# A change to a kernel

A Trainium2 kernel in raw Bass. Each change is traced through the code before it is run; then its result is given, and at the end why.

## The inputs

From the reference program:

~~~python
kernel_name = 'mk_gnn_ffn_d2_gnn_r8_d41df2'
~~~

The reference program's inputs, by name, type and shape:

~~~text
x: float32 [6250, 256]
src: int32 [100000]
dst: int32 [100000]
edge_weight: float32 [100000]
L0_gnn_W0: float32 [256, 256]
L0_gnn_as0: float32 [4, 64]
L0_gnn_ad0: float32 [4, 64]
L0_gnn_b0: float32 [256]
L0_gnn_W1: float32 [256, 256]
L0_gnn_as1: float32 [4, 64]
L0_gnn_ad1: float32 [4, 64]
L0_gnn_b1: float32 [256]
L0_gnn_W2: float32 [256, 256]
L0_gnn_as2: float32 [4, 64]
L0_gnn_ad2: float32 [4, 64]
L0_gnn_b2: float32 [256]
L0_ffn_Wr: float32 [256, 8]
L0_ffn_W1s: float32 [256, 1024]
L0_ffn_b1s: float32 [1024]
L0_ffn_W2s: float32 [1024, 256]
L0_ffn_b2s: float32 [256]
L0_ffn_W1p: float32 [8, 256, 1024]
L0_ffn_b1p: float32 [8, 1024]
L0_ffn_W2p: float32 [8, 1024, 256]
L0_ffn_b2p: float32 [8, 256]
L1_gnn_W1: float32 [256, 256]
L1_gnn_b1: float32 [256]
L1_gnn_W2: float32 [256, 256]
L1_gnn_b2: float32 [256]
L1_ffn_sW1: float32 [256, 256]
L1_ffn_sb1: float32 [256]
L1_ffn_sW2: float32 [256, 128]
L1_ffn_sb2: float32 [128]
L1_ffn_sW3: float32 [128, 256]
L1_ffn_sb3: float32 [256]
L1_ffn_eW1: float32 [4, 256, 128]
L1_ffn_eb1: float32 [4, 128]
L1_ffn_eW2: float32 [4, 128, 64]
L1_ffn_eb2: float32 [4, 64]
L1_ffn_eW3: float32 [4, 64, 256]
L1_ffn_eb3: float32 [4, 256]
L1_ffn_gW: float32 [256, 4]
L1_ffn_gb: float32 [4]
~~~

## The kernel

This version passes the check below. Parts that the changes do not touch are left out, as marked.

~~~python
from contextlib import ExitStack
import numpy as np
import concourse.bass as bass
from concourse import mybir
F32 = mybir.dt.float32
I32 = mybir.dt.int32
U32 = mybir.dt.uint32
BF16 = mybir.dt.bfloat16
ALU = mybir.AluOpType
ACT = mybir.ActivationFunctionType
AX = mybir.AxisListType
P = 128
D = 256
NN = 6250
NE = 100000
NT = -(-NN // P)
NP = NT * P
EC = -(-NE // P)
EP = EC * P
H = 4
# ... lines 21 to 30 left out
GB = W * GP
NG = -(-EC // GB)
# ... lines 33 to 38 left out
SLOTS = 2 * GB
# ... lines 40 to 44 left out
AW = D + 2 * H
HB = H * GB
TB = NG * GB
UT = 7
NB = NT // UT
CH = UT * P // 2
assert UT * NB == NT and CH <= 512
E0, F0 = 8, 1024
E1 = 4
FILL = 13
GS = 2 * P
SHG = -(-NP // GS)
MAXG = SHG + 2 * NP // GS + E0
# ... lines 58 to 63 left out
class Stage(ExitStack):
    def __init__(self, kit):
        super().__init__()
        self.kit, self.sems = kit, []
    def sb(self, name, shape, dt=F32):
        self.kit.n += 1
        return self.enter_context(self.kit.nc.sbuf_tensor(f"{name}_{self.kit.n}", shape, dt))
    def ps(self, name, shape, dt=F32):
        self.kit.n += 1
        n = int(np.prod(shape[1:]))
        whole = self.enter_context(self.kit.nc.psum_tensor(f"{name}_{self.kit.n}", [P, -(-n // 512) * 512], dt))
# ... lines 75 to 79 left out
    def sem(self, name):
        self.kit.n += 1
        if not self.sems:
            self.callback(self.zero_sems)
        s = self.kit.nc.alloc_semaphore(f"{name}_{self.kit.n}")
        self.sems.append(s)
        return s
    def pool_sem(self, name):
        self.kit.n += 1
        return self.kit.nc.alloc_semaphore(f"{name}_{self.kit.n}")
# ... lines 90 to 93 left out
            def _(pool):
                for s in self.sems:
                    pool.sem_clear(s)
        for s in self.sems:
            nc.release_semaphore(s)
class Chain:
    def __init__(self, eng, sem):
        self.eng, self.sem, self.n = eng, sem, 0
    def link(self, ins):
        self.n += 1
        ins.then_inc(self.sem, 1)
        self.eng.wait_ge(self.sem, self.n)
def ds(start, size=1):
    return bass.ds(start, size)
def constants(nc, kit, c):
    with kit.stage() as st:
        zeroed = st.sem("zeroed")
        made = st.sem("made")
        counted = st.sem("counted")
# ... lines 113 to 115 left out
            def _(pool):
                nc.gpsimd.memset(c.ident[:, :], 0.0).then_inc(zeroed, 1)
                nc.gpsimd.memset(c.ones[:, :], 1.0).then_inc(made, 1)
                pool.wait_ge(zeroed, 1)
                nc.gpsimd.affine_select(out=c.ident[:, :], in_=c.ident[:, :], compare_op=ALU.not_equal,
                                        fill=1.0, base=0, pattern=[[-1, P]], channel_multiplier=1
                                        ).then_inc(made, 1)
                nc.gpsimd.iota(iota_i[:, :], pattern=[[1, P + 1]], base=0, channel_multiplier=0
                               ).then_inc(counted, 1)
            @block.vector
            def _(dve):
                dve.wait_ge(counted, 1)
                nc.vector.tensor_copy(c.iota[:, :], iota_i[:, :]).then_inc(made, 1)
def step_tables(nc, kit, c, a):
    with kit.stage() as st:
        sb, ps, sem = st.sb, st.ps, st.sem
# ... lines 132 to 161 left out
        zsp = sb("zsp", [P, EC * 8])
# ... lines 163 to 171 left out
        loaded = sem("loaded")
        dve_own = sem("dve_own")
        numbered = sem("numbered")
        table = sem("table")
        filled = sem("filled")
        counted = sem("counted")
        summed = sem("summed")
        chosen = sem("chosen")
        fetched = st.pool_sem("fetched")
# ... lines 181 to 188 left out
        answered = st.pool_sem("answered")
        with nc.Block() as block:
            @block.sync
            def _(sp):
                sp.dma_start(dst_i[:, :], a["dst"][1:1 + EP].rearrange("(p j) -> p j", p=P)).then_inc(loaded, 16)
                sp.dma_start(prev_i[:, :], a["dst"][0:EP].rearrange("(p j) -> p j", p=P)).then_inc(loaded, 16)
                sp.dma_start(next_i[:, :], a["dst"][2:2 + EP].rearrange("(p j) -> p j", p=P)).then_inc(loaded, 16)
                e = a["dst"][1:1 + EP].rearrange("(t q) -> t q", q=P)
                sp.dma_start(c.t_dst[0:EC, :], e).then_inc(table, 16)
                sp.dma_start(last_i[:, :], e[:, P - 1:P].rearrange("t o -> o t"), allow_slow_non_contiguous=True
                             ).then_inc(ends_in, 16)
                sp.wait_ge(numbered, 2)
                sp.dma_start(c.t_dst[EC:TROWS, :], c.far_i[0:TROWS - EC, :]).then_inc(table, 16)
                sp.wait_ge(cleared, 2)
                full, tail = ROWC * P * P, ROWR * P
                for rows, of in ((rows_i, a["src"]), (rows_w, a["edge_weight"])):
                    sp.dma_start(rows[:, 0:ROWC, :], of[0:full].rearrange("(k p q) -> p k q", p=P, q=P)
                                 ).then_inc(lined, 16)
                    sp.dma_start(rows[0:ROWR, ROWC, :], of[full:full + tail].rearrange("(p q) -> p q", q=P)
                                 ).then_inc(lined, 16)
                sp.wait_ge(numbered, 3)
                sp.dma_start(c.spread.rearrange("(p j) c -> p (j c)", p=P), zsp[:, 0:EC * H]).then_inc(filled, 16)
                width = FILL * D
# ... lines 212 to 221 stand in the diff
                nc.gpsimd.iota(c.far_i[:, :], pattern=[[0, P]], base=FAR, channel_multiplier=0).then_inc(numbered, 1)
                nc.gpsimd.memset(zsp[:, :], 0.0).then_inc(numbered, 1)
                pool.wait_ge(asked, 1)
                pool.wait_ge(table, 2 * 16)
                pool.indirect_dma_start(found_i[:, :], None, c.t_dst,
                                        bass.IndirectOffsetOnAxis(ap=sought_i[:, 0:1], axis=0)).then_inc(answered, 16)
                pool.wait_ge(chosen, 1)
                for k in range(GC):
                    at = bass.IndirectOffsetOnAxis(ap=te_i[:, k:k + 1], axis=0)
                    pool.indirect_dma_start(rows_d[:, k, :], None, c.t_dst, at).then_inc(fetched, 16)
            @block.vector
            def _(dve):
# ... lines 234 to 239 left out
                dve.wait_ge(numbered, 2)
# ... lines 241 to 248 left out
                dve.wait_ge(loaded, 48)
# ... lines 250 to 339 left out
            def _(act):
                act.wait_ge(ends_put, 1)
                for j in range(2):
                    nc.scalar.activation(c.last[:, j * (EC // 2):(j + 1) * (EC // 2)], plast[:, j, 0:EC // 2], ACT.Copy
                                         ).then_inc(ends_kept, 1)
# ... lines 345 to 369 left out
    return pool.indirect_dma_start(c.spread, bass.IndirectOffsetOnAxis(ap=c.first_edge[:, t:t + 1], axis=0),
                                   c.logit[:, t, H:2 * H], None, bounds_check=EP - 1, oob_is_err=False)
def norm_stage(nc, kit, c, a, X, add, outs, want, route=None):
    project, turn = want == "project", want != "rows"
    with kit.stage() as st:
        sb, ps, sem = st.sb, st.ps, st.sem
        xin = sb("xin", [P, 2 * UT, D]) if add == "input" else None
        xs = sb("xs", [P, UT, D]) if turn else None
        stats = sb("stats", [P, UT, 6])
        mv = sb("mv", [P, UT, 2])
        rstd, std = sb("rstd", [P, UT, 1]), sb("std", [P, UT, 1])
        eps = sb("eps", [P, 1])
        varied = sem("varied")
        rooted = sem("rooted")
        pT = [ps(f"pT{k}", [P, 2, P]) for k in range(2)] if turn else None
        loaded = st.pool_sem("loaded")
        read = sem("read")
        own = sem("own")
        summed = sem("summed")
        normed = sem("normed")
# ... lines 390 to 392 left out
        stored = sem("stored")
        passed = [sem(f"passed{k}") for k in range(4)]
# ... lines 395 to 404 left out
        with nc.Block() as block:
            if project:
                @block.gpsimd
                def _(pool):
                    def scatter(i):
                        for k in range(UT):
                            pool.wait_ge(hkept, i * UT + (k + 1 + UT))
                            first_terms(pool, c, i * UT + k).then_inc(spread, 16)
# ... lines 413 to 425 left out
                def _(pool):
                    with pool.Fori(0, NB) as i:
                        pool.wait_ge(read, i + 1)
                        pool.sem_inc(passed[3], 1)
                        pool.dma_start(xin[:, ds((i & 1) * UT, UT), :], a["x"][ds(i * (UT * P), UT * P), :].rearrange(
                            "(k p) d -> p k d", p=P)).then_inc(loaded, 16)
                        pool.wait_ge(loaded, (i + 1) * 16)
                        pool.sem_inc(passed[3], 1)
            if want in ("rows", "both"):
                @block.sync
                def _(sp):
                    with sp.Fori(0, NB) as i:
                        if want == "rows":
                            sp.wait_ge(normed, (i + 1) * UT)
                        else:
                            sp.wait_ge(rowed, i + 2)
                        sp.dma_start(outs["rows"][ds(i * (UT * P), UT * P), :].rearrange("(k p) d -> p k d", p=P),
                                     outs["rows_sb"][:, ds(i * UT, UT), :]).then_inc(stored, 16)
                    sp.wait_ge(stored, 16 * NB)
            elif project:
                @block.sync
                def _(sp):
                    for k in range(UT):
                        sp.sem_inc(hstored[k], 16)
                    with sp.Fori(0, NB) as i:
                        for k in range(UT):
                            sp.wait_ge(hkept, i * UT + (k + 1 + UT))
                            r = ds((i * UT + k) * P, P)
                            sp.dma_start(outs["rows"][r, :], hs[:, k, 0:RW]).then_inc(hstored[k], 16)
                    for k in range(UT):
                        sp.wait_ge(hstored[k], 16 * NB + 16)
            @block.vector
            def _(dve):
# ... lines 459 to 461 left out
                with dve.Fori(0, NB) as i:
                    o = i * 3
                    tiles = ds(i * UT, UT)
# ... lines 465 to 593 left out
def block_tables(nc, kit, c, a):
    L = len(c.wps)
    with kit.stage() as st:
        sb, ps, sem = st.sb, st.ps, st.sem
        far = sb("far", [2, TB * P - EP])
        none = sb("none", [H, TB * P - EP])
        cut = sb("cut", [1, 2, NG, 1])
# ... lines 601 to 603 left out
        filled, stored, cuts, loaded = sem("filled"), sem("stored"), sem("cuts"), sem("loaded")
# ... lines 605 to 608 left out
        pa = ps("pa", [P, L, 2, 2 * H])
        w_loaded = [sem(f"w_loaded{l}") for l in range(L)]
        clear, w_turned, w_kept, prod, done = sem("clear"), sem("w_turned"), sem("w_kept"), sem("prod"), sem("done")
# ... lines 612 to 620 left out
        own, asked, placed, shifted = sem("own"), sem("asked"), sem("placed"), sem("shifted")
# ... lines 622 to 659 left out
            def _(pool):
                for i in range(NB):
                    pool.wait_ge(asked, i + 1)
                    for t in range(i * UT, (i + 1) * UT):
                        pool.indirect_dma_start(found_i[:, t, :], None, c.t_dst,
                                                bass.IndirectOffsetOnAxis(ap=block_i[:, t:t + 1], axis=0)
                                                ).then_inc(answered[i], 16)
# ... lines 667 to 741 left out
def attention_pass(nc, kit, c, table, accs):
    OWN = -(-EC * H // AW)
    with kit.stage() as st:
        sb, ps, sem = st.sb, st.ps, st.sem
        rows = sb("rows", [P, SLOTS, AW])
        hot = [sb(f"hot{j}", [P, 2, P]) for j in range(2)]
        ix = sb("ix", [P, 2, GB], I32)
        zero = sb("zero", [1, AW], BF16)
        terms = sb("terms", [P, H, GB])
        x, up, top = sb("x", [HB, P]), sb("up", [HB, P]), sb("top", [HB, P])
# ... lines 752 to 755 left out
        run = sb("run", [1, 2, 2, HB])
# ... lines 757 to 772 left out
        link = sem("link")
        re_read, filled, wrote, got = sem("re_read"), sem("filled"), sem("wrote"), sem("got")
        at_end, rows_in, rows_out, brought = sem("at_end"), sem("rows_in"), sem("rows_out"), sem("brought")
# ... lines 776 to 779 left out
        own = free[:, 0:EC * H].rearrange("p (j h) -> p j h", h=H)
# ... lines 781 to 786 left out
        passed = [sem(f"passed{k}") for k in range(4)]
        LINKS = 13
# ... lines 789 to 796 left out
            def _(sp):
                sp.dma_start(own, c.spread.rearrange("(p j) c -> p j c", p=P)).then_inc(re_read, 16)
                sp.wait_ge(filled, 1)
                sp.dma_start(c.d_rows[:, 0:EP].rearrange("h (p j) -> p h j", p=P), node).then_inc(wrote, 16)
                sp.wait_ge(wrote, 16)
                for h in range(H):
                    sp.dma_start(c.dT[h * GB:(h + 1) * GB, :, :],
                                 c.d_rows[h, :].rearrange("(m b q) -> b m q", b=GB, q=P)).then_inc(got, 16)
                with sp.Fori(0, NG // 2) as i:
                    for h in range(2):
                        m = i * 2 + h
                        sp.wait_ge(carried, m + 1)
                        sp.dma_start(run[0:1, h, :, :], c.pass_d[ds(m), :, :]).then_inc(run_in[h], 16)
# ... lines 810 to 1051 left out
def edge_pass(nc, kit, c, table, accs):
    with kit.stage() as st:
        sb, ps, sem = st.sb, st.ps, st.sem
        rows = sb("rows", [P, SLOTS, D])
        hot = [sb(f"hot{j}", [P, 2, P]) for j in range(2)]
        ix = sb("ix", [P, 2, GB], I32)
        zero = sb("zero", [1, D], BF16)
# ... lines 1059 to 1063 left out
        saved, added = sem("saved"), sem("added")
# ... lines 1065 to 1072 left out
        passed = [sem(f"passed{k}") for k in range(4)]
# ... lines 1074 to 1077 left out
        with nc.Block() as block:
# ... lines 1079 to 1154 left out
            def _(act):
                with act.Fori(0, NG) as m:
                    low, high = tiles_of(act, m)
                    act.wait_ge(saved, m + 1)
                    with act.Fori(low, high) as n:
                        u = m + n
                        act.wait_ge(summed, u + 1)
                        nc.scalar.activation(accs[:, ds(n), 0:D].rearrange("p o d -> p (o d)"),
                                             acc[:, ds(u & 1), 0:D].rearrange("p o d -> p (o d)"), ACT.Copy
                                             ).then_inc(kept, 1)
            @block.tensor
            def _(pe):
# ... lines 1167 to 1170 left out
                with pe.Fori(0, NG // 2) as i:
                    for h in range(2):
                        m = i * 2 + h
                        tiles = tiles_of(pe, m)
# ... lines 1175 to 1196 left out
def attention_end(nc, kit, c, table, accs, outs):
    project = "sbuf" not in outs
    with kit.stage() as st:
        sb, ps, sem = st.sb, st.ps, st.sem
# ... lines 1201 to 1209 left out
        loaded = [sem(f"loaded{i}") for i in range(NB)]
        stored = [sem(f"stored{k}") for k in range(UT)]
        own, fin_made, turned = sem("own"), sem("fin_made"), sem("turned")
# ... lines 1213 to 1215 left out
        passed = [sem(f"passed{k}") for k in range(4)]
        def ring2(k):
            return UT + max(k - 1, 0)
        with nc.Block() as block:
            if project:
                @block.gpsimd
                def _(pool):
                    for t in range(NT):
                        pool.wait_ge(hkept, t + 1 + UT)
                        first_terms(pool, c, t).then_inc(spread, 16)
                    pool.wait_ge(spread, 16 * NT)
            @block.vector
            def _(dve):
# ... lines 1229 to 1249 left out
                for i in range(NB):
                    o = i * 3 + links
                    tiles = slice(i * UT, (i + 1) * UT)
# ... lines 1253 to 1263 left out
                    for k in range(UT):
                        t = slice(i * UT + k, i * UT + k + 1)
                        bias = c.gbias[:, :].rearrange("p (o d) -> p o d", o=1)
# ... lines 1267 to 1273 left out
                def _(sp):
                    for i in range(NB):
                        sp.dma_start(own_row[:, i * UT:(i + 1) * UT, :], table[i * (UT * P):(i + 1) * (UT * P), 0:D]
                                     .rearrange("(k p) d -> p k d", p=P)).then_inc(loaded[i], 16)
                    for i in range(NB):
                        sp.wait_ge(loaded[i], 16)
                @block.scalar
                def _(act):
                    act.wait_ge(differed, 1)
                    nc.scalar.activation(part[:, :, :, :], gone[:, :, :, :], ACT.Exp).then_inc(exped, 1)
# ... lines 1284 to 1342 left out
def mix_end(nc, kit, c, acc, table, outs):
    with kit.stage() as st:
        sb, ps, sem = st.sb, st.ps, st.sem
# ... lines 1346 to 1352 left out
        prod, hkept, made, squared = sem("prod"), sem("hkept"), sem("made"), sem("squared")
# ... lines 1354 to 1356 left out
            def _(sp):
                for i in range(NB):
                    sp.dma_start(outs["sbuf"][:, i * UT:(i + 1) * UT, :],
                                 table[i * UT * P:(i + 1) * UT * P, :].rearrange("(k p) d -> p k d", p=P)
                                 ).then_inc(emb_in, 16)
                    sp.wait_ge(emb_in, (i + 1) * 16)
# ... lines 1363 to 1424 left out
def router(nc, kit, c, pG, E, gbias, at_f, w1, w2, gate):
    with kit.stage() as st:
        sb, ps, sem = st.sb, st.ps, st.sem
# ... lines 1428 to 1434 left out
        own, asked, given = sem("own"), sem("asked"), sem("given")
        with nc.Block() as block:
            @block.vector
            def _(dve):
# ... lines 1439 to 1475 left out
                iota = c.iota[:, 0:E].rearrange("p (o e) -> p o e", o=1).to_broadcast([P, NT, E])
# ... lines 1477 to 1483 left out
            def _(act):
                act.wait_ge(asked, 1)
                nc.scalar.activation(ex[:, :, :], ex[:, :, :], ACT.Exp).then_inc(given, 1)
                act.wait_ge(asked, 2)
                nc.scalar.activation(dd[:, :, :], dd[:, :, :], ACT.Exp).then_inc(given, 1)
                if gbias is not None:
                    act.wait_ge(asked, 3)
                    nc.scalar.activation(w2[:, :, :], w2[:, :, :], ACT.Exp).then_inc(given, 1)
def assign_slots(nc, kit, c, pick, slot_i, group_i):
    with kit.stage() as st:
        sb, ps, sem = st.sb, st.ps, st.sem
        row_i, row = sb("row_i", [P, 1], I32), sb("row", [P, 1])
        before = sb("before", [P, P])
# ... lines 1497 to 1502 left out
        zero = sb("zero", [P, E0])
        first = sb("first", [P, E0 + 2])
        base = sb("base", [P, 1, E0])
# ... lines 1506 to 1508 left out
        numbered, own, ready, summed = sem("numbered"), sem("own"), sem("ready"), sem("summed")
        with nc.Block() as block:
            @block.gpsimd
            def _(pool):
                nc.gpsimd.iota(row_i[:, :], pattern=[[0, 1]], base=0, channel_multiplier=1).then_inc(numbered, 1)
            @block.tensor
            def _(pe):
                pe.wait_ge(ready, 1)
                nc.tensor.matmul(pre[:, :], before[:, :], tot[:, :], start=True, stop=True)
                nc.tensor.matmul(cnt[:, :], c.ones[:, :], tot[:, :], start=True, stop=True).then_inc(summed, 1)
            @block.vector
            def _(dve):
                v = nc.vector
                ch = Chain(dve, own)
                iota = c.iota[:, 0:E0].rearrange("p (o e) -> p o e", o=1).to_broadcast([P, NT, E0])
# ... lines 1524 to 1535 left out
                dve.wait_ge(numbered, 1)
                ch.link(v.tensor_copy(row[:, :], row_i[:, :]))
                v.tensor_scalar(before[:, :], c.iota[:, 0:P], row[:, :], None, ALU.is_gt).then_inc(ready, 1)
# ... lines 1539 to 1544 left out
                ch.link(v.tensor_tensor_scan(first[:, 2:], ng[:, :], zero[:, :], float(SHG), ALU.add, ALU.add))
                ch.link(v.tensor_copy(group_i[:, :], first[0:1, :]))
                ch.link(v.tensor_scalar(base[:, 0, :], first[:, 1:E0 + 1], float(GS), -1.0, ALU.mult, ALU.add))
                ch.link(v.tensor_tensor(base[:, 0, :], base[:, 0, :], pre[:, :], ALU.add))
                ch.link(v.tensor_tensor(rank[:, :, :], rank[:, :, :], base[:, :, :].to_broadcast([P, NT, E0]), ALU.add))
                for j in range(2):
# ... lines 1551 to 1557 stand in the diff
        w2 = [sb(f"w2{b}", [P, FT0, D]) for b in range(2)]
        b1 = [sb(f"b1{b}", [P, FT0]) for b in range(2)]
        b2 = [sb(f"b2{b}", [P, D]) for b in range(2)]
# ... lines 1561 to 1566 stand in the diff
        put = st.pool_sem("put")
        got = sem("got")
        xt_put = sem("xt_put")
        up = sem("up")
# ... lines 1571 to 1577 stand in the diff
        def experts(eng, body):
            body((0, SHG), 0, 1)
            with eng.Fori(0, E0 // 2) as i:
                body([eng.value_load(group_i[0:1, ds(i * 2 + (1 + j))], min_val=SHG, max_val=MAXG)
                      for j in range(2)], 1, i + 1)
                body([eng.value_load(group_i[0:1, ds(i * 2 + (2 + j))], min_val=SHG, max_val=MAXG)
                      for j in range(2)], 0, i + 2)
        def load_weights(pool, e, b):
            for to, fr in ((w1[b][:, :, :], a["W1all"][e, :, :].rearrange("o (k p) f -> p (o k) f", p=P)),
                           (w2[b][:, :, :], a["W2all"][e, :, :].rearrange("o (f p) d -> p (o f) d", p=P)),
                           (b1[b][:, :], a["b1all"][e, :, :].rearrange("o p f -> p (o f)")),
                           (b2[b][:, :], a["b2all"][e, :].to_broadcast([P, D]))):
                pool.dma_start(to, fr).then_inc(w_loaded[b], 16)
# ... lines 1591 to 1609 stand in the diff
                    if not isinstance(g, int) or g:
                        sp.wait_ge(xt_put, g)
                        sp.sem_inc(passed[4], 1)
                    for a in range(P // 32):
                        to = xg[a * 32:a * 32 + 32, :, :].rearrange("i k (u j) -> i (k u) j", j=32)
                        for k in range(2):
                            at = k * P + a * 32
# ... lines 1617 to 1642 stand in the diff
                pe.sem_inc(down, 2)
                def expert(span, b, loads):
                    pe.wait_ge(w_loaded[b], loads * 64)
                    pe.sem_inc(passed[1], 1)
                    with pe.Fori(*span) as g:
# ... lines 1648 to 1655 left out
                        pe.wait_ge(made, g + 1)
                        pe.sem_inc(passed[1], 1)
                        for t in range(2):
# ... lines 1659 to 1664 left out
                            ins.then_inc(down, 1)
                experts(pe, expert)
            @block.scalar
            def _(act):
                act.sem_inc(bent, FT0)
                def expert(span, b, loads):
                    act.wait_ge(w_loaded[b], loads * 64)
                    act.sem_inc(passed[2], 1)
                    with act.Fori(*span) as g:
                        act.wait_ge(down, g * 2 + 2)
                        for f in range(FT0):
                            act.wait_ge(up, g * FT0 + (f + 1))
                            act.sem_inc(passed[2], 1)
                            nc.scalar.activation(hT[:, f, :], p1[f % 4][:, :], ACT.Gelu, bias=b1[b][:, f:f + 1]
                                                 ).then_inc(bent, 1)
                experts(act, expert)
            @block.vector
# ... lines 1682 to 1687 stand in the diff
                        dve.wait_ge(up, g * FT0)
# ... lines 1689 to 1743 stand in the diff
                act.wait_ge(stored, 16 * NB)
            @block.vector
            def _(dve):
# ... lines 1747 to 1777 stand in the diff
        sw1, sw2, sw3 = sb("sw1", [P, 2, D]), sb("sw2", [P, 2, P]), sb("sw3", [P, D])
        ew1, ew2, ew3 = sb("ew1", [P, E1, 2, P]), sb("ew2", [P, E1, P]), sb("ew3", [P, 2, D])
        sb1, sb2, sb3 = sb("sb1", [P, 2]), sb("sb2", [P, 1]), sb("sb3", [P, D])
        eb1, eb2, eb3 = sb("eb1", [P, E1]), sb("eb2", [P, 2]), sb("eb3", [P, E1, D])
        h1 = sb("h1", [P, 6, UT * P])
# ... lines 1783 to 1788 left out
        loaded, up, bent, down, added, stored = (sem(x) for x in (
            "loaded", "up", "bent", "down", "added", "stored"))
        emptied, turned, flat, gates_out, gated, biased = (sem(x) for x in (
            "emptied", "turned", "flat", "gates_out", "gated", "biased"))
        spread = [sem(f"spread{b}") for b in range(2)]
        passed = [sem(f"passed{k}") for k in range(3)]
        UPS = 2 * (6 + 3)
        NL = 15
        with nc.Block() as block:
            @block.sync
            def _(sp):
                sp.wait_ge(emptied, 1)
                for to, fr in (
# ... lines 1802 to 1816 left out
                    sp.dma_start(to, fr).then_inc(loaded, 16)
                for o in range(2):
                    sp.dma_start(eb2[o * 64:o * 64 + 64, :], a["L1_ffn_eb2"][:, o:E1:2], allow_slow_non_contiguous=True
                                 ).then_inc(loaded, 16)
                sp.wait_ge(flat, 2)
                for k in range(2):
                    sp.dma_start(c.gates[k * P:k * P + gate_t[k].shape[0], :], gate_t[k][:, :]).then_inc(gates_out, 16)
                sp.wait_ge(gates_out, 32)
                per_head = c.gates.rearrange("(t k o) q -> o k t q", k=2, o=2)
                def gates(i):
# ... lines 1827 to 1833 left out
                for i in range(NB):
# ... lines 1835 to 1837 left out
                    sp.wait_ge(added, (i + 1) * UT + 1)
                    sp.dma_start(out[i * UT * P:(i + 1) * UT * P, :].rearrange("(k p) d -> p k d", p=P),
                                 X[:, i * UT:(i + 1) * UT, :]).then_inc(stored, 16)
# ... lines 1841 to 1887 left out
            def _(act):
# ... lines 1889 to 1894 left out
                with act.Fori(0, NB) as i:
                    act.wait_ge(down, i * UT + 1)
                    for m in range(2):
                        cols = slice(m * CH, (m + 1) * CH)
                        for j in range(9):
# ... lines 1900 to 1902 left out
                            if j < 6:
                                to, fr = h1[:, j, cols], pb[:, 0:CH]
                                bias = sb1[:, j:j + 1] if j < 2 else eb1[:, j - 2:j - 1]
                            elif j == 6:
                                to, fr, bias = h2[:, cols], pb[:, 0:CH], sb2[:, :]
                            else:
                                to, fr, bias = g2[:, j - 7, cols], pb[:, 0:CH], eb2[:, j - 7:j - 6]
                            nc.scalar.activation(to, fr, ACT.Relu, bias=bias).then_inc(bent, 1)
            @block.vector
            def _(dve):
                v = nc.vector
                v.memset(ew2[:, :, :], 0.0).then_inc(emptied, 1)
                dve.sem_inc(added, 1)
                dve.wait_ge(loaded, NL * 16)
                dve.wait_ge(flat, 2)
                for i in range(NB):
# ... lines 1919 to 1935 left out
                    for t in range(UT):
                        n = i * UT + t
                        dve.wait_ge(down, n + 2)
                        dve.wait_ge(biased, n * 5 + 5)
                        v.tensor_tensor(X[:, n, :], X[:, n, :], p3[t % 4][:, 0:D], ALU.add).then_inc(added, 1)
class Consts:
    pass
def loads(nc, kit, pairs):
    with kit.stage() as st:
        loaded = st.sem("loaded")
        with nc.Block() as block:
            @block.sync
            def _(sp):
                for to, fr in pairs:
                    sp.dma_start(to, fr).then_inc(loaded, 16)
                sp.wait_ge(loaded, 16 * len(pairs))
def program(nc, a, out):
    kit = Kit(nc)
    c = Consts()
    def dram(name, shape, dt=F32):
        return nc.dram_tensor(name, shape, dt).ap()
    c.t_dst = dram("t_dst", [TROWS, P], I32)
    c.spread = dram("spread", [EP, H])
    c.pens = dram("pens", [2, TB * P])
# ... lines 1960 to 1967 stand in the diff
        c.ident, c.ones = whole.sb("ident", [P, P]), whole.sb("ones", [P, P])
        c.iota = whole.sb("iota", [P, P + 1])
        c.idx = whole.sb("idx", [P, IDXC], I32)
        c.ew = whole.sb("ew", [P, NG * GB])
        c.drel = whole.sb("drel", [P, GMAX])
        c.units = whole.sb("units", [1, 4, P], I32)
        c.steps = whole.sb("steps", [1, 2 * P], I32)
        accs = whole.sb("accs", [P, NT, AW])
        X = accs[:, :, 0:D]
# ... lines 1977 to 1986 left out
            c.last = gat.sb("last", [P, EC])
# ... lines 1988 to 2003 left out
        with kit.stage() as rest:
            xT = rest.sb("xT", [P, 2, NP])
            gate = rest.sb("gate", [P, NT, E1])
            gw, gb = rest.sb("gw", [P, 2, E1]), rest.sb("gb", [P, 1, E1])
            with kit.stage() as st:
                with kit.stage() as moe:
                    rows = moe.sb("rows", [P, NT, D])
                    pick = moe.sb("pick", [P, NT, 2])
                    w1, w2 = moe.sb("w1", [P, NT, 1]), moe.sb("w2", [P, NT, 1])
                    slot_i = moe.sb("slot_i", [P, NT, 2], I32)
                    group_i = moe.sb("group_i", [1, E0 + 2], I32)
                    wr = moe.sb("wr", [P, 2, E0])
                    loads(nc, kit, [(wr[:, :, :], a["L0_ffn_Wr"].rearrange("(k p) e -> p k e", p=P))])
                    with kit.stage() as route:
                        pG = route.ps("pG", [P, NT, E0])
                        norm_stage(nc, kit, c, a, X, "input", {"sbuf": xT, "rows": slots_in, "rows_sb": rows}, "both",
                                   (wr, pG))
# ... lines 2021 to 2028 stand in the diff
                b = st.sb("b", [P, D])
                loads(nc, kit, [
                    (w[:, 0:2, :], a["W1T"].rearrange("(k p) n -> p k n", p=P)),
                    (w[:, 2:4, :], a["W2T"].rearrange("(k p) n -> p k n", p=P)),
                    (c.gbias[:, :], a["L1_gnn_b1"].rearrange("(o n) -> o n", o=1).to_broadcast([P, D])),
                    (b[:, :], a["L1_gnn_b2"].rearrange("(o n) -> o n", o=1).to_broadcast([P, D])),
# ... lines 2035 to 2039 left out
                rows = st.sb("rows", [P, NT, D])
# ... lines 2041 to 2047 left out
                           route.sb("w2", [P, NT, 1]), gate)
            experts_relu(nc, kit, c, a, xT, gate, X, out)
def add_into(nc, kit, to, ap):
    with kit.stage() as st:
        done = st.sem("done")
        with nc.Block() as block:
            @block.vector
            def _(dve):
                nc.vector.tensor_tensor(to, to, ap, ALU.add).then_inc(done, 1)
def inverse_norms(nc, kit, s):
    with kit.stage() as st:
        rooted, own = st.sem("rooted"), st.sem("own")
        with nc.Block() as block:
            @block.scalar
            def _(act):
                nc.scalar.activation(s[:, :], s[:, :], ACT.Sqrt).then_inc(rooted, 1)
            @block.vector
            def _(dve):
                dve.wait_ge(rooted, 1)
                nc.vector.tensor_scalar(s[:, :], s[:, :], 1e-12, None, ALU.max).then_inc(own, 1)
                dve.wait_ge(own, 1)
                nc.vector.reciprocal(s[:, :], s[:, :]).then_inc(own, 1)
# ... lines 2070 to 2098 left out
~~~

## The check

Each version is built for the chip and then run in the instruction-level simulator with its race detector on. The run must end, and the outputs must be finite and agree with the reference within bounds. A version can fail by a data race, a semaphore race, a deadlock, NaN or inf, wrong values, a read of memory that it has not written, or a refusal by the build. The simulator fills memory that was never written with NaN and refuses most reads of bytes that still belong to an earlier tile.

## Change 1, to the kernel above

~~~diff
--- before.py
+++ after.py
@@ -212,10 +212,7 @@
                 empty = c.slots_in[NP:(MAXG + 1) * GS, :].rearrange("(f p r) d -> f p (r d)", p=P, r=FILL)
                 for f in range(empty.shape[0]):
                     sp.dma_start(empty[f, :, :], zsp[:, 0:width]).then_inc(filled, 16)
-                few = (SHG + 2 * NP // GS) * GS
-                sp.dma_start(c.slots_out[few:, :].rearrange("(p r) d -> p (r d)", p=P),
-                             zsp[:, 0:((MAXG + 1) * GS - few) // P * D]).then_inc(filled, 16)
-                sp.wait_ge(filled, (empty.shape[0] + 2) * 16)
+                sp.wait_ge(filled, (empty.shape[0] + 1) * 16)
             @block.gpsimd
             def _(pool):
                 nc.gpsimd.iota(gnum_i[:, :], pattern=[[P, GC]], base=0, channel_multiplier=1).then_inc(numbered, 1)
@@ -1551,7 +1548,7 @@
                     ch.link(v.tensor_tensor(hit[j][:, :, :], hit[j][:, :, :], rank[:, :, :], ALU.mult))
                     ch.link(v.tensor_reduce(slot[:, :, j], hit[j][:, :, :], AX.X, ALU.add))
                 ch.link(v.tensor_copy(slot_i[:, :, :], slot[:, :, :]))
-def experts_gelu(nc, kit, c, a, rows, slot_i, group_i, slots_in, slots_out, hT):
+def experts_gelu(nc, kit, c, a, rows, slot_i, gates, group_i, slots_in, X, hT, room):
     with kit.stage() as st:
         sb, ps, sem = st.sb, st.ps, st.sem
         w1 = [sb(f"w1{b}", [P, 2, F0]) for b in range(2)]
@@ -1561,6 +1558,13 @@
         xg = sb("xg", [P, 2, GS])
         xt = sb("xt", [P, 2, GS])
         ys = sb("ys", [P, 2, D])
+        SLOTS = (MAXG + 1) * 2
+        kind = room[:, 0:SLOTS * 2].rearrange("p (s c) -> p s c", c=2)
+        kind_of = room[:, 512:512 + NT * 4].rearrange("p (t j c) -> p t j c", j=2, c=2)
+        zero = room[:, 1024:1024 + D]
+        spare_i = sb("spare_i", [P, SLOTS], I32)
+        node_i = sb("node_i", [P, NT], I32)
+        to_row = sb("to_row", [P, 2], I32)
         p1 = [ps(f"p1{k}", [P, GS]) for k in range(4)]
         p2 = [ps(f"p2{k}", [P, D]) for k in range(2)]
         w_loaded = [st.pool_sem(f"w_loaded{b}") for b in range(2)]
@@ -1571,7 +1575,10 @@
         bent = sem("bent")
         down = sem("down")
         made = sem("made")
-        stored = sem("stored")
+        mixed, ranked = sem("mixed"), sem("ranked")
+        numbered, own, listed, filled = sem("numbered"), sem("own"), sem("listed"), sem("filled")
+        kind_got, emptied = sem("kind_got"), sem("emptied")
+        kind_put, stored = st.pool_sem("kind_put"), st.pool_sem("stored")
         done = sem("done")
         passed = [sem(f"passed{k}") for k in range(5)]
         LOADS = P // 32 * 2 * 16
@@ -1591,19 +1598,45 @@
         with nc.Block() as block:
             @block.gpsimd
             def _(pool):
+                nc.gpsimd.iota(node_i[:, :], pattern=[[P, NT]], base=0, channel_multiplier=1).then_inc(numbered, 1)
+                nc.gpsimd.iota(spare_i[:, :], pattern=[[1, SLOTS]], base=0, channel_multiplier=SLOTS
+                               ).then_inc(numbered, 1)
                 load_weights(pool, slice(0, 1), 0)
                 load_weights(pool, slice(1, 2), 1)
                 for t in range(NT):
                     for j in range(2):
                         pool.indirect_dma_start(slots_in, bass.IndirectOffsetOnAxis(ap=slot_i[:, t, j:j + 1], axis=0),
                                                 rows[:, t, :], None).then_inc(put, 16)
+                pool.wait_ge(emptied, 1)
+                for t in range(2 * SHG):
+                    pool.dma_start(c.routed[t * P:(t + 1) * P, :], zero).then_inc(stored, 16)
+                pool.wait_ge(listed, 1)
+                pool.wait_ge(filled, 16)
+                for t in range(NT):
+                    for j in range(2):
+                        pool.indirect_dma_start(c.slot_of, bass.IndirectOffsetOnAxis(ap=slot_i[:, t, j:j + 1], axis=0),
+                                                kind_of[:, t, j, :], None).then_inc(kind_put, 16)
+                pool.wait_ge(done, 1)
+                load_weights(pool, slice(2, 3), 0)
+                pool.wait_ge(stored, SHG * 32)
+                def scatter(i, o):
+                    span = [pool.value_load(group_i[0:1, ds(i * 2 + (o + j))], min_val=SHG, max_val=MAXG)
+                            for j in range(2)]
+                    with pool.Fori(*span) as g:
+                        pool.wait_ge(made, g + 2)
+                        pool.sem_inc(passed[0], 1)
+                        for t in range(2):
+                            pool.indirect_dma_start(c.routed,
+                                                    bass.IndirectOffsetOnAxis(ap=to_row[:, t:t + 1], axis=0),
+                                                    ys[:, t, :], None, compute_op=ALU.add).then_inc(stored, 16)
                 with pool.Fori(0, E0 // 2 - 1) as i:
                     for b in range(2):
-                        pool.wait_ge(done, i * 2 + (b + 1))
+                        scatter(i, 1 + b)
+                        pool.wait_ge(done, i * 2 + (b + 2))
                         pool.sem_inc(passed[0], 1)
-                        load_weights(pool, ds(i * 2 + (2 + b)), b)
-                pool.wait_ge(done, E0 - 1)
-                load_weights(pool, slice(E0, E0 + 1), 0)
+                        load_weights(pool, ds(i * 2 + (3 + b)), 1 - b)
+                for b in range(2):
+                    scatter(E0 // 2 - 1, 1 + b)
             @block.sync
             def _(sp):
                 def load(g):
@@ -1617,26 +1650,28 @@
                             sp.dma_start(to[:, k * GS // 32:(k + 1) * GS // 32, :],
                                          slots_in[ds(g * GS, GS), at:at + 32].rearrange("(u i) j -> i u j", i=32)
                                          ).then_inc(got, 16)
-                def store(g):
-                    sp.wait_ge(made, g + 2)
-                    sp.dma_start(slots_out[ds(g * GS, GS), :].rearrange("(k p) d -> p k d", p=P), ys[:, :, :]
-                                 ).then_inc(stored, 16)
-                sp.sem_inc(stored, 16)
+                def load_kind(g):
+                    sp.dma_start(kind[:, ds(g * 2, 2), :],
+                                 c.slot_of[ds(g * GS, GS), :].rearrange("(k p) c -> p k c", p=P)).then_inc(kind_got, 16)
                 load(0)
                 load(1)
+                sp.wait_ge(listed, 1)
+                sp.dma_start(c.slot_of.rearrange("(p s) c -> p s c", p=P), kind[:, :, :]).then_inc(filled, 16)
                 with sp.Fori(0, SHG - 2) as g:
                     load(g + 2)
-                    store(g)
                 sp.wait_ge(put, 2 * NT * 16)
                 load(SHG)
-                store(SHG - 2)
+                sp.wait_ge(filled, 16)
+                sp.sem_inc(kind_got, SHG * 16)
+                sp.wait_ge(kind_put, 2 * NT * 16)
+                load_kind(SHG)
                 last = sp.value_load(group_i[0:1, E0 + 1:E0 + 2], min_val=SHG + E0, max_val=MAXG)
-                with sp.Fori(SHG - 1, last - 1) as g:
-                    load(g + 2)
-                    store(g)
-                store(last - 1)
-                sp.wait_ge(stored, last * 16 + 16)
+                with sp.Fori(SHG + 1, last + 1) as g:
+                    load(g)
+                    load_kind(g)
+                sp.wait_ge(stored, last * 32)
                 sp.wait_ge(got, last * LOADS + LOADS)
+                sp.wait_ge(kind_got, last * 16 + 16)
                 sp.sem_inc(passed[4], 1)
             @block.tensor
             def _(pe):
@@ -1682,6 +1717,15 @@
             def _(dve):
                 v = nc.vector
                 dve.sem_inc(made, 1)
+                ch = Chain(dve, own)
+                v.memset(zero, 0.0).then_inc(emptied, 1)
+                dve.wait_ge(numbered, 2)
+                ch.link(v.tensor_scalar(spare_i[:, :], spare_i[:, :], P - 1, None, ALU.bitwise_and))
+                v.memset(kind[:, :, 1], 0.0)
+                for j in range(2):
+                    v.tensor_copy(kind_of[:, :, j, 0], node_i[:, :])
+                    v.tensor_copy(kind_of[:, :, j, 1], gates[j][:, :, 0])
+                v.tensor_scalar(kind[:, :, 0], spare_i[:, :], float(NP), None, ALU.add).then_inc(listed, 1)
                 def copy(g):
                     dve.wait_ge(got, g * LOADS + LOADS)
                     if not isinstance(g, int) or g:
@@ -1689,55 +1733,74 @@
                     dve.sem_inc(passed[3], 1)
                     v.transpose(xt[:, :, :].rearrange("p k s -> p (k s)"), xg[:, :, :].rearrange("p k s -> p (k s)")
                                 ).then_inc(xt_put, 1)
+                def rows_out(g, b):
+                    for t in range(2):
+                        dve.wait_ge(down, g * 2 + (3 + t))
+                        dve.sem_inc(passed[3], 1)
+                        ins = v.tensor_tensor(ys[:, t, :], p2[t][:, :], b2[b][:, :], ALU.add)
+                    ins.then_inc(mixed, 1)
+                    dve.wait_ge(mixed, g + 1)
+                def shared():
+                    dve.wait_ge(w_loaded[0], 64)
+                    with dve.Fori(0, SHG - 1) as g:
+                        copy(g + 1)
+                        dve.wait_ge(made, g + 1)
+                        rows_out(g, 0)
+                        x = X[:, ds(g * 2, 2), :]
+                        v.tensor_tensor(x, x, ys[:, :, :], ALU.add).then_inc(made, 1)
+                    g, n = SHG - 1, NT - (SHG - 1) * 2
+                    copy(g + 1)
+                    dve.wait_ge(made, g + 1)
+                    rows_out(g, 0)
+                    x = X[:, g * 2:NT, :]
+                    v.tensor_tensor(x, x, ys[:, 0:n, :], ALU.add).then_inc(made, 1)
+                    dve.wait_ge(made, SHG + 1)
+                    dve.sem_inc(done, 1)
                 def expert(span, b, loads):
+                    if isinstance(loads, int):
+                        return shared()
                     dve.wait_ge(w_loaded[b], loads * 64)
                     dve.sem_inc(passed[3], 1)
                     with dve.Fori(*span) as g:
                         copy(g + 1)
-                        dve.wait_ge(stored, (g + 1) * 16)
-                        for t in range(2):
-                            dve.wait_ge(down, g * 2 + (3 + t))
-                            dve.sem_inc(passed[3], 1)
-                            ins = v.tensor_tensor(ys[:, t, :], p2[t][:, :], b2[b][:, :], ALU.add)
-                        ins.then_inc(made, 1)
+                        dve.wait_ge(stored, g * 32)
+                        dve.wait_ge(made, g + 1)
+                        dve.wait_ge(kind_got, g * 16 + 16)
+                        dve.sem_inc(passed[3], 1)
+                        v.tensor_copy(to_row[:, :], kind[:, ds(g * 2, 2), 0]).then_inc(ranked, 1)
+                        rows_out(g, b)
+                        v.tensor_tensor(ys[:, :, :], ys[:, :, :], kind[:, ds(g * 2, 2), 1:2].to_broadcast([P, 2, D]),
+                                        ALU.mult).then_inc(made, 1)
                     dve.wait_ge(made, span[1] + 1)
                     dve.sem_inc(done, 1)
                 copy(0)
                 experts(dve, expert)
-def combine(nc, kit, c, slot_i, w1, w2, slots_out, X, emb, table):
-    R = 4
+def combine(nc, kit, c, X, emb, table):
+    R = 3
     with kit.stage() as st:
         sb, sem = st.sb, st.sem
-        shared = sb("shared", [P, R, D])
-        routed = sb("routed", [P, R, 2, D])
+        routed = sb("routed", [P, R, UT, D])
         stats = sb("stats", [P, UT, 6])
-        mv = sb("mv", [P, UT, 2])
-        std, rstd, eps = sb("std", [P, UT]), sb("rstd", [P, UT]), sb("eps", [P, 1])
+        mv = sb("mv", [P, 2, UT, 2])
+        std, rstd, eps = sb("std", [P, 2, UT]), sb("rstd", [P, UT]), sb("eps", [P, 1])
         loaded = [sem(f"loaded{k}") for k in range(R)]
-        got = [st.pool_sem(f"got{k}") for k in range(R)]
         own, added, varied, rooted = sem("own"), sem("added"), sem("varied"), sem("rooted")
         normed, stored = sem("normed"), sem("stored")
         with nc.Block() as block:
             @block.sync
             def _(sp):
-                for t in range(NT):
-                    if t >= R:
-                        sp.wait_ge(added, t - R + 1)
-                    sp.dma_start(shared[:, t % R, :], slots_out[t * P:(t + 1) * P, :]).then_inc(loaded[t % R], 16)
-            @block.gpsimd
-            def _(pool):
-                for t in range(NT):
-                    if t >= R:
-                        pool.wait_ge(added, t - R + 1)
-                    for j in range(2):
-                        pool.indirect_dma_start(routed[:, t % R, j, :], None, slots_out,
-                                                bass.IndirectOffsetOnAxis(ap=slot_i[:, t, j:j + 1], axis=0)
-                                                ).then_inc(got[t % R], 16)
+                for i in range(NB):
+                    if i >= R:
+                        sp.wait_ge(added, i - R + 1)
+                    sp.dma_start(routed[:, i % R, :, :],
+                                 c.routed[i * UT * P:(i + 1) * UT * P, :].rearrange("(k p) d -> p k d", p=P)
+                                 ).then_inc(loaded[i % R], 16)
             @block.scalar
             def _(act):
                 for i in range(NB):
                     act.wait_ge(varied, i + 2)
-                    nc.scalar.activation(std[:, :], mv[:, :, 1], ACT.Sqrt, bias=eps[:, :]).then_inc(rooted, 1)
+                    nc.scalar.activation(std[:, i % 2, :], mv[:, i % 2, :, 1], ACT.Sqrt, bias=eps[:, :]
+                                         ).then_inc(rooted, 1)
                     act.wait_ge(normed, (i + 1) * UT)
                     act.dma_start(table[i * UT * P:(i + 1) * UT * P, :].rearrange("(k p) d -> p k d", p=P),
                                   emb[:, i * UT:(i + 1) * UT, :]).then_inc(stored, 16)
@@ -1747,31 +1810,31 @@
                 v = nc.vector
                 ch = Chain(dve, own)
                 v.memset(eps[:, :], LN_EPS).then_inc(varied, 1)
-                def add(t):
-                    dve.wait_ge(loaded[t % R], (t // R + 1) * 16)
-                    ch.link(v.tensor_tensor(X[:, t, :], X[:, t, :], shared[:, t % R, :], ALU.add))
-                    dve.wait_ge(got[t % R], (t // R + 1) * 32)
-                    ch.link(v.scalar_tensor_tensor(out=X[:, t, :], in0=routed[:, t % R, 0, :], scalar=w1[:, t, :],
-                                                   in1=X[:, t, :], op0=ALU.mult, op1=ALU.add))
-                    v.scalar_tensor_tensor(out=X[:, t, :], in0=routed[:, t % R, 1, :], scalar=w2[:, t, :],
-                                           in1=X[:, t, :], op0=ALU.mult, op1=ALU.add).then_inc(added, 1)
-                for i in range(NB):
-                    tiles = range(i * UT, (i + 1) * UT)
-                    for t in tiles:
-                        add(t)
-                    dve.wait_ge(added, tiles.stop)
-                    for k, t in enumerate(tiles):
-                        ins = v.bn_stats(stats[:, k, :], X[:, t, :])
+                def vary(i):
+                    tiles = X[:, i * UT:(i + 1) * UT, :]
+                    dve.wait_ge(loaded[i % R], (i // R + 1) * 16)
+                    v.tensor_tensor(tiles, tiles, routed[:, i % R, :, :], ALU.add).then_inc(added, 1)
+                    dve.wait_ge(added, i + 1)
+                    for k in range(UT):
+                        ins = v.bn_stats(stats[:, k, :], X[:, i * UT + k, :])
                     ch.link(ins)
                     for k in range(UT):
-                        ins = v.bn_aggr(mv[:, k, :], stats[:, k, :])
+                        ins = v.bn_aggr(mv[:, i % 2, k, :], stats[:, k, :])
                     ins.then_inc(varied, 1)
+                    dve.wait_ge(varied, i + 2)
+                def norm(i):
                     dve.wait_ge(rooted, i + 1)
-                    ch.link(v.reciprocal(rstd[:, :], std[:, :]))
-                    for k, t in enumerate(tiles):
-                        v.tensor_scalar(emb[:, t, :], X[:, t, :], mv[:, k, 0:1], rstd[:, k:k + 1],
+                    ch.link(v.reciprocal(rstd[:, :], std[:, i % 2, :]))
+                    for k in range(UT):
+                        t = i * UT + k
+                        v.tensor_scalar(emb[:, t, :], X[:, t, :], mv[:, i % 2, k, 0:1], rstd[:, k:k + 1],
                                         ALU.subtract, ALU.mult).then_inc(normed, 1)
-                    dve.wait_ge(normed, tiles.stop)
+                    dve.wait_ge(normed, (i + 1) * UT)
+                for i in range(NB + 1):
+                    if i < NB:
+                        vary(i)
+                    if i:
+                        norm(i - 1)
 def experts_relu(nc, kit, c, a, xT, gate, X, out):
     with kit.stage() as st:
         sb, ps, sem = st.sb, st.ps, st.sem
@@ -1960,8 +2023,10 @@
     c.d_rows = dram("d_rows", [H, TB * P])
     c.pass_d = dram("pass_d", [NG, 2, HB])
     c.gates = dram("gates", [NT * E1, P])
-    slots_in, slots_out = (dram(n, [(MAXG + 1) * GS, D]) for n in ("slots_in", "slots_out"))
-    c.slots_in, c.slots_out = slots_in, slots_out
+    slots_in = dram("slots_in", [(MAXG + 1) * GS, D])
+    c.slots_in = slots_in
+    c.slot_of = dram("slot_of", [(MAXG + 1) * GS, 2])
+    c.routed = dram("routed", [NP + P, D])
     table = [dram(f"table{k}", [NP, RW]) for k in range(2)]
     emb = dram("emb", [NP, D])
     with kit.stage() as whole:
@@ -2021,8 +2086,8 @@
                         router(nc, kit, c, pG, E0, None, pick, w1, w2, None)
                     assign_slots(nc, kit, c, pick, slot_i, group_i)
                     hT = xT[:, 0, 0:FT0 * GS].rearrange("p (f s) -> p f s", f=FT0)
-                    experts_gelu(nc, kit, c, a, rows, slot_i, group_i, slots_in, slots_out, hT)
-                    combine(nc, kit, c, slot_i, w1, w2, slots_out, X, rows, emb)
+                    experts_gelu(nc, kit, c, a, rows, slot_i, (w1, w2), group_i, slots_in, X, hT, xT[:, 1, :])
+                    combine(nc, kit, c, X, rows, emb)
                 sumsq = st.sb("sumsq", [P, NT])
                 w = st.sb("w", [P, 4, D])
                 c.gbias = st.sb("gbias", [P, D])
~~~

### Trace

1. Hunks in order.
- `step_tables`: the `slots_out` tail fill goes; the `filled` wait falls by 16.
- `experts_gelu` signature and buffers: `kind`, `kind_of`, `zero` as views of `room`; `spare_i`, `node_i`, `to_row` new.
- Semaphores: `mixed`, `ranked`, `numbered`, `own`, `listed`, `filled`, `kind_got`, `emptied`, `kind_put`; `stored` moves to the pool kind.
- Pool: two iotas, zeroing of `c.routed`, scatter of (node, gate) into `c.slot_of`, accumulating scatters of `ys`, reordered weight loads.
- SP: `store` goes, `load_kind` and the fill of `slot_of` come.
- DVE: setup, `rows_out`, `shared`, new expert body.
- `combine`: batches of 7 tiles, `mv` and `std` doubled, gathers gone.
- `program`: `slots_out` replaced by `slot_of` and `routed`; calls altered.

2. Numbers: NT=49, NP=6272, GS=256, SHG=25, MAXG=25+49+8=82. Local `SLOTS`=166. `slots_in` rows 6272 to 21248 are 14976 = 9×1664, so `empty.shape[0]`=9, plus the `c.spread` DMA gives 10 increments. `(empty.shape[0] + 1) * 16` agrees. No printed reader of `slots_out` is left.

3. Room: `hT` is `xT[:, 0, 0:2048]`; `room` is `xT[:, 1, :]`. `kind` takes 0:332, `kind_of` 512:708, `zero` 1024:1280: disjoint. `w1` and `w2` come whole from the router. `combine` grows by about 9 KiB in a stage that no longer holds the experts' weights (two `w1` and two `w2` buffers at 8 KiB each), so space is no concern.

4. Is every row of `c.routed` written before it is accumulated into? `for t in range(2 * SHG)` covers 50×128 = 6400 = NP+P rows. They add 800 to `stored`; `pool.wait_ge(stored, SHG * 32)` is 800. The source is ordered by `pool.wait_ge(emptied, 1)`. Closed.

5. `slot_of`: the DVE builds `kind` and `kind_of`, then increments `listed`; SP writes all 21248 rows (128×166) and increments `filled`; the pool scatters after `filled` 16; SP reads after `wait_ge(kind_put, 2 * NT * 16)`. `load_kind(25)` overwrites `kind` only after `sp.wait_ge(filled, 16)`. The and with 127 is followed by `ch.link`, so the later add sees it. Closed.

6. Weights. After `done` 1, slice 2 goes to buffer 0. i=0, b=0: scatter expert 1, `done` 2, slice 3 to buffer 1. b=1: scatter expert 2, `done` 3, slice 4 to buffer 0. Last, i=2, b=1: `done` 7, slice 8 to buffer 0. The two final scatters cover experts 7 and 8. Each load follows the last use of its buffer, and expert 2's weights are asked for before scatter 1 blocks, so no cycle appears. DVE setup needs only the two iotas, first in the pool's stream.

7. `ys` and `to_row`. At g=25 the DVE waits `stored` 800; it ends with `made` 27; the pool waits `g + 2` = 27 and adds 32, giving 832; at g=26 the DVE waits 832. Both buffers are therefore free before reuse, and successive groups' accumulates are ordered. In `shared`, `made` starts at 1 and reaches 26 = SHG+1; the last group has n=1 and uses `X[:, 48:49, :]`. `dve.wait_ge(mixed, g + 1)` orders the bias add before the add into X. Closed.

8. Two scatters of one group run without a wait between them. Can both name one row? A real node occurs once per expert. A spare slot's row is NP + slot % 128, so slots 256g+p and 256g+128+p share a row. If an expert's last group holds 50 tokens, p from 50 to 127 is spare in both DMAs, and both accumulate into `routed[6272+p]`. The Trainium skill's DMA page says that nothing holds the bytes between an accumulate's read and its write, and that the same queue does not order two DMAs. The added values are zero by the gate, and `combine` never reads rows from NP on, so values survive. It is an unordered pair, dependent on the expert counts.

9. `kind_got`. SP first adds 25×16 = 400. `load_kind(25)` adds 16, to 416. Next, the loop starts at 26: `load(26)` waits `xt_put` 26, which `copy(25)` meets at the end of `shared`, before any `kind_got` wait. Then `load_kind(26)` is issued, adding 16 more. SP never waits on `kind_got` between them.

10. What does the DVE wait on at g=25? `copy(26)` first, needing all of `load(26)`; then `dve.wait_ge(kind_got, g * 16 + 16)` = 416. At that point SP may already have issued `load_kind(26)`, since it follows `load(26)` with no wait. Both are in flight on one semaphore: 400 plus any 16 of 32 possible increments meets 416. Does `got` for group 26 prove `load_kind(25)` landed? It is another semaphore, and the DMA page says completion is not FIFO per issuing engine and asks for one semaphore per in-flight slot. Nothing closes this.

11. A middle trip is alike: g=40, `load_kind(41)` is gated by `xt_put` 41, which `copy(40)` gives in trip 39, ahead of the wait for 656. The last trip has `load_kind(last)` in flight too. So every routed group has the overlap, whatever the routing. The old `store` did not: its next issue needed `made`, which came after the `stored` wait. The other printed prefix waits, such as `loaded[i]` in `attention_end`, have a semaphore each or are gated.

12. End totals: `kind_got` is 400 + 16(last−24) = 16·last+16, matching; `stored` reaches 32·last. No hang.

13. `combine`: `vary(0)`, `vary(1)`, `norm(0)`, `vary(2)`; `mv[:, 0]` is rewritten only after `norm(0)` waited for `rooted` 1 and `normed` 7. `routed` slot 0 is reloaded for i=3 after `added` 1. `varied` reaches i+2. Closed.

14. Weighing: values, ends and bounds hold. The `kind_got` wait can be met by the next group's load in every routed group, and is met before any scatter of a partly filled group. The spare-row overlap of step 8 comes second and depends on counts and on how the detector sees indirect rows. The forecast is a semaphore race on `kind_got`, with some doubt over whether same-queue completions are treated as ordered.

Verdict before the run: it fails with a semaphore race (chance of passing: 27 in 100).

### Result

The version failed with a data race.

~~~text
RaceCondition: Single-core race (core 0)
READ(routed) without proper synchronization with prior op WRITE(routed) that updates stored_620 to 1616, but this READ only waited on stored_620 >= 1600 since its last clear or decrement (48 increments before that are not counted). Both are SDMA packets (numbered per (queue, engine) ring, over the whole run, in the order their producers registered them): prior is packet #2891 on SWDGE queue 0 (qPoolDynamic) engine 3; current is packet #2892 on SWDGE queue 0 (qPoolDynamic) engine 3: same ring (engine 3), but no packet from #2891 up to (not including) #2892 carries DMB, and a bit on the later pa [cut]
Prior Instruction I-11351 :  PL DMACopy out=[dt.float32@routed_set:[[256, 6400], [1, 256]]] in=[dt.float32@ys_592_set:[[512, 128], [1, 256]], dt.int32@to_row_595_set:[[2, 128], [1, 1]], R[Pool_last_index_11349]] queue=qPoolDynamic mode=Copy oob_is_err=True cce_op=AluOpType.add single_packet=False ant_dge_precooked=False  update:S[stored_620]+=16
Current Instruction I-11354 :  PL DMACopy out=[dt.float32@routed_set:[[256, 6400], [1, 256]]] in=[dt.float32@ys_592_set+256:[[512, 128], [1, 256]], dt.int32@to_row_595_set+1:[[2, 128], [1, 1]], R[Pool_last_index_11352]] queue=qPoolDynamic mode=Copy oob_is_err=True cce_op=AluOpType.add single_packet=False ant_dge_precooked=False  update:S[stored_620]+=16
~~~

## Trying a fix

Step 8 found it: I-11351 raises stored_620 to 1616, while I-11354 has only 1600 = 50*32 behind it, so these are group 50's two scatters, likely sharing spare rows. The second needs a wait for 1616. Step 10's kind_got overlap is mended likewise.

~~~diff
--- before.py
+++ after.py
@@ -1625,6 +1625,7 @@
                     with pool.Fori(*span) as g:
                         pool.wait_ge(made, g + 2)
-                        pool.sem_inc(passed[0], 1)
                         for t in range(2):
+                            pool.wait_ge(stored, g * 32 + t * 16)
+                            pool.sem_inc(passed[0], 1)
                             pool.indirect_dma_start(c.routed,
                                                     bass.IndirectOffsetOnAxis(ap=to_row[:, t:t + 1], axis=0),
@@ -1652,4 +1653,6 @@
                                          ).then_inc(got, 16)
                 def load_kind(g):
+                    sp.wait_ge(kind_got, g * 16)
+                    sp.sem_inc(passed[4], 1)
                     sp.dma_start(kind[:, ds(g * 2, 2), :],
                                  c.slot_of[ds(g * GS, GS), :].rearrange("(k p) c -> p k c", p=P)).then_inc(kind_got, 16)
~~~

At group g the total is g*32 before the first scatter and g*32+16 after it, so the second starts only when the first has landed. For kind_got, 400 precedes load_kind(25) and g*16 precedes each later load, so no increment overtakes a counted one. Both new waits rest on earlier work of their own queue, so no cycle appears, and totals at the end stay equal. A fault hidden later, in combine or the values, is the remaining risk. Chance of passing: 80 in 100.

The patched version passed the check.

The run confirms the patch as a whole, not on a chip. The `stored` wait cures the reported pair and gives up the overlap of a group's two scatters. Distinct spare rows for both halves, in a larger `c.routed`, would be another place. "kind_got overlap is mended likewise" is wrong: `got` already covered that load, so the `load_kind` wait only adds order. No run tested the `load_kind` hunk alone.

## Why change 1 failed

The DMA page of the Trainium skill decides it: an accumulate's read and later write are not held together, so a second one on the same bytes needs the first's semaphore. Before the change, one plain `store` per group wrote distinct rows of `slots_out`. The message does not print the shared rows; by step 8 a real node occurs once per expert, so they can only be spare rows. On a chip (not run) the code shows no harm if the rows are spare: their addends are multiplied by the gate 0, and `combine` reads only below NP.

The trace in hindsight. Step 8 had the pair and the spare-row arithmetic, but step 14 ranked it below `kind_got`, and that ranking was wrong. Step 10's "Nothing closes this" was false. It set `got` aside because it "is another semaphore", without working out k. `load_kind` has 128 partitions outermost and each DMA of `load` has 32, so by the DMA page's rule each runs on all 16 engines. SP issues `load_kind(25)` before `load(26)`, and the page's strongly ordered increment lands after every earlier write from that engine, across its queues. The full `got` count in `copy(26)` therefore implies that `load_kind(25)` and its 16 increments have landed, so the wait for 416 cannot be met early by the next load. Step 11's claim for every routed group falls likewise, and so does step 14's that the next group's load can meet the wait. The failing run agrees: it reached group 50 with no report on `kind_got`. The patched version's extra wait in `load_kind` was therefore not needed. Step 7's claim about accumulates holds between groups, as it said.

To carry over. When a store becomes accumulating scatters, check whether two of them between waits can name one row, padding rows included. Before calling a shared DMA semaphore racy, check whether a full count already waited on, from later DMAs of the same queue on all the same engines, covers the earlier ones.
